# A change to a kernel

A Trainium2 kernel in raw Bass. Each change is traced through the code before it is run; then its result is given, and at the end why.

## The inputs

From the reference program:

~~~python
kernel_name = 'mk_recurrent_d1_jaxref_r8_1667d9'
~~~

The reference program's inputs, by name, type and shape:

~~~text
L0_attn_hidden_states: float32 [2, 1024, 256]
L0_attn_in_proj_w: float32 [1344, 256]
L0_attn_conv_w: float32 [768, 4]
L0_attn_conv_b: float32 [768]
L0_attn_dt_bias: float32 [64]
L0_attn_A_log: float32 [64]
L0_attn_D: float32 [64]
L0_attn_norm_w: float32 [512]
L0_attn_out_proj_w: float32 [256, 512]
L0_ffn_router_w: float32 [256, 8]
L0_ffn_gate_w: float32 [8, 256, 512]
L0_ffn_up_w: float32 [8, 256, 512]
L0_ffn_down_w: float32 [8, 512, 256]
~~~

## The kernel

This version passes the check below. Parts that the changes do not touch are left out, as marked.

~~~python
from contextlib import ExitStack
import concourse.bass as bass
import numpy as np
from concourse import mybir
FP32 = mybir.dt.float32
I32 = mybir.dt.int32
U32 = mybir.dt.uint32
ALU = mybir.AluOpType
ACT = mybir.ActivationFunctionType
AX = mybir.AxisListType
P = 128
BATCH, SEQ, DM = 2, 1024, 256
DIN, HEADS, HD, NST, KC = 512, 64, 8, 128, 4
EXPERTS, DFF = 8, 512
EPS = 1e-5
TOK = BATCH * SEQ
TILES = TOK // P
TB = SEQ // P
GT = 4
GROUPS = TILES // GT
GW = GT * P
QB = TB // GT
DK = DM // P
HB = DIN // P
XB = HB + 2
# ... lines 26 to 28 left out
XSLOTS = SUF + 1
M_PRE, M_NEXT, M_SAME = LEVELS - 1, LEVELS, LEVELS + 1
MAPS = LEVELS + 2
KF = DFF // P
# ... lines 33 to 38 stand in the diff
N_CONST = C_MASK + LEVELS - 1
D_BASE = 16
V_BIAS, V_ALOG, V_D = 0, HEADS, 2 * HEADS
LOG1P_DEGREE = 10
# ... lines 43 to 57 left out
def batch_steps():
    steps = []
# ... lines 60 to 62 left out
    cut = [0, 4, 7, 10]
    for u in range(TB):
        if u < 3:
            steps += [("conv", 1, i) for i in range(cut[u], cut[u + 1])]
        if u + 1 < TB:
# ... lines 68 to 84 stand in the diff
    STEPS, A_BATCH, D_BATCH = batch_steps()
    assert A_BATCH % RING == 0 and D_BATCH % RING == 0
    A_P1 = 4 * GROUPS
# ... lines 88 to 98 stand in the diff
            return ctx.enter_context(nc.sbuf_tensor(name, [P, cols], dt))
        def sem(name):
            return ctx.enter_context(nc.semaphore(name))
        CONST = sb("CONST", N_CONST * P)[:, :].rearrange("p (m t) -> p m t", m=N_CONST)
        W_MAIN = sb("W_MAIN", DK * 2 * (DIN + P))[:, :].rearrange("p (k n) -> p k n", k=DK)
# ... lines 104 to 110 left out
        DA = sb("DA", TILES * HEADS)
        PROB = sb("PROB", TILES)
        POS = sb("POS", TILES, U32)
        EXPERT_OF = sb("EXPERT_OF", NT + 1, I32)
        VARS = sb("VARS", TILES)
# ... lines 116 to 127 stand in the diff
            assert place[0] <= ARENA_COLS, place[0]
            return ARENA[:, at:at + cols]
        RAW = [part(KC - 1 + GW) for _ in range(2)]
        HIST = [part(XB * (KC - 1)).rearrange("p (b j) -> p b j", b=XB) for _ in range(2)]
# ... lines 132 to 139 stand in the diff
        ETOT = [part(HEADS) for _ in range(4)]
        E2 = [part(XSLOTS * HEADS).rearrange("p (l h) -> p l h", l=XSLOTS) for _ in range(2)]
        GM = [part((LEVELS - 1) * P).rearrange("p (l t) -> p l t", l=LEVELS - 1) for _ in range(2)]
        GD = part(2)
# ... lines 144 to 149 left out
        HG = [part(DIN).rearrange("p (b t) -> p b t", b=HB) for _ in range(2)]
        SQS = [part(P) for _ in range(2)]
        SQ = [part(DIN).rearrange("p (b t) -> p b t", b=HB) for _ in range(2)]
        S = part(DIN)
        S1 = part(DIN)
        BT = [part(P) for _ in range(2)]
# ... lines 156 to 162 stand in the diff
        STATS = part(TILES * 6).rearrange("p (t s) -> p t s", t=TILES)
        MV = part(TILES * 2).rearrange("p (t s) -> p t s", t=TILES)
        VE = part(TILES)
        RS = part(TILES)
        DTR = part(TILES * RW)
# ... lines 168 to 175 left out
        IOTAT, IOTATF = part(NT * EXPERTS), part(NT * EXPERTS)
        FIRST = part(TILES)
        CNTI, CNTS = part(EXPERTS).bitcast(I32), part(EXPERTS).bitcast(I32)
        CNTF, BASE128 = part(EXPERTS), part(EXPERTS)
        ENDS = [part(EXPERTS), part(EXPERTS)]
# ... lines 181 to 199 stand in the diff
            return [sem(n) for n in names.split()]
        a_written, a_moved, d_written, d_moved = sems("a_written a_moved d_written d_moved")
        dve_chain, pool_chain, act_chain = sems("dve_chain pool_chain act_chain")
        x_loaded = [sem(f"x_loaded{g}") for g in range(GROUPS)]
        consts_in, w_loaded, iota_made, zero_made, slots_zeroed = sems(
            "consts_in w_loaded iota_made zero_made slots_zeroed")
        var_ready, rstd_ready, xn_ready, xn_kept = sems("var_ready rstd_ready xn_ready xn_kept")
        abs_ready, u_ready, ea_ready, da_ready, sig_ready, hot_ready = sems(
            "abs_ready u_ready ea_ready da_ready sig_ready hot_ready")
        v_ready, rank_written, routed, scattered, w_out_scaled, taps_halved = sems(
            "v_ready rank_written routed scattered w_out_scaled taps_halved")
        conv_done, taps_done, tanh_done, hist_zero, state_zero = sems(
            "conv_done taps_done tanh_done hist_zero state_zero")
        e2_ready, x_scaled, s1_ready, y0_ready = sems("e2_ready x_scaled s1_ready y0_ready")
        w0_ready, hg_ready, sq_made, sq_ready, p_chain, y_chain = sems(
# ... lines 215 to 228 stand in the diff
        def odd(ap, lev):
            m = 1 << lev
            if len(ap.shape) == 2:
                return ap.rearrange("p (q o m) -> p q o m", o=2, m=m)[:, :, 1, :]
            return ap.rearrange("p b (q o m) -> p b q o m", o=2, m=m)[:, :, :, 1, :]
        BX, BG, BU, BH = ([BA[0], BD[0]], [BA[1], BD[1]], [BA[2], BD[2]], [BA[3], BD[3]])
# ... lines 235 to 240 left out
        tail_a = {u: a for kind, u, _, a, _ in STEPS if kind == "tail"}
# ... lines 242 to 244 left out
        def a_no(b, i):
            return b * A_BATCH + (A_P1 + i)
        def d_no(b, i):
            return b * D_BATCH + (D_BASE + i)
        def before(at, per_batch, u, back):
            return at[u - back] if u >= back else at[u - back + TB] - per_batch
        def cols_of(u):
            return slice((u % GT) * P, (u % GT + 1) * P)
        def heads_of(ap, b, u):
            return ap[:, bass.ds(b * (TB * HEADS) + u * HEADS, HEADS)]
# ... lines 255 to 261 stand in the diff
            sp.dma_start(HEADV[:, :], head_v[0:1, :].to_broadcast([P, 3 * HEADS])).then_inc(consts_in, 16)
            sp.dma_start(CONVC, conv_c.rearrange("p (b j) -> p b j", j=KC + 1)).then_inc(consts_in, 16)
            sp.dma_start(NORMC[:, :], norm_c).then_inc(consts_in, 16)
# ... lines 265 to 322 stand in the diff
            with pool.Fori(0, GROUPS) as g:
                pool.wait_ge(var_ready, g + 1)
                nc.gpsimd.tensor_tensor(out=RS[:, bass.ds(g * GT, GT)], in0=VE[:, bass.ds(g * GT, GT)],
                                        in1=MHALF[:, 0:GT], op=ALU.pow).then_inc(rstd_ready, 1)
            pool.wait_ge(routed, 1)
            pool.wait_ge(slots_zeroed, 16)
            pool.wait_ge(xn_kept, GROUPS)
            for t in range(TILES):
                pool.indirect_dma_start(
                    out=xs_dram, out_offset=bass.IndirectOffsetOnAxis(ap=POS[:, t:t + 1], axis=0),
                    in_=XN[:, t, :], in_offset=None).then_inc(scattered, 16)
            pool.wait_ge(scattered, 16 * TILES)
            pool.sem_inc(e2_ready, 2)
            pool.sem_inc(s1_ready, 2)
# ... lines 337 to 343 stand in the diff
                for kind, u, _, a0, d0 in STEPS:
                    if kind != "mid":
                        continue
                    par, q, tile = u % 2, u // GT, b * TB + u
                    dt = heads_of(DT, b, u)
                    pool.wait_ge(s1_ready, tile + 2)
                    pool.wait_ge(a_moved, a_no(b, pair_a[u - par] + 1) + (RING + 1))
                    nc.gpsimd.tensor_tensor(
                        out=E2[par], in0=E[par][:, 0:XSLOTS, 0, :],
                        in1=dt.unsqueeze(1).to_broadcast([P, XSLOTS, HEADS]), op=ALU.mult).then_inc(e2_ready, 1)
                    pool.wait_ge(e2_ready, tile + 3)
                    pool.wait_ge(a_moved, a_no(b, head_a[u]) + (RING + 1))
                    for slot in range(XSLOTS):
                        chunk = slot // 2 if slot < SUF else NEW
                        pool.wait_ge(d_moved, d_no(b, before(mid_d, D_BATCH, u, 2) + chunk) + (RING + 1))
                        nc.gpsimd.tensor_tensor(
                            out=XS[par][:, slot, :].rearrange("p (a h) -> p a h", a=HD),
                            in0=E2[par][:, slot, :].unsqueeze(1).to_broadcast([P, HD, HEADS]),
                            in1=XT[par].rearrange("p (a h) -> p a h", a=HD), op=ALU.mult).then_inc(x_scaled, 1)
                    pool.wait_ge(a_moved, a_no(b, turn_a[u] + 2) + (RING + 1))
                    pool.wait_ge(hg_ready, tile + 1)
                    nc.gpsimd.tensor_tensor(
                        out=Y[par], in0=XBC[q][:, 0:HB, cols_of(u)],
                        in1=ET[par][:, M_SAME, :].unsqueeze(1).to_broadcast([P, HB, P]),
                        op=ALU.mult).then_inc(y0_ready, 1)
# ... lines 369 to 371 left out
                        pool.wait_ge(d_moved, d_no(b, mid_d[u - 1] + NEW) + (RING + 1))
                    nc.gpsimd.tensor_tensor(
                        out=S1.rearrange("p (a h) -> p a h", a=HD), in0=S.rearrange("p (a h) -> p a h", a=HD),
                        in1=ETOT[u % 4].unsqueeze(1).to_broadcast([P, HD, HEADS]),
# ... lines 376 to 398 stand in the diff
                                         BA[h][:, :].rearrange("p (c k t) -> p c k t", c=2, k=DK), ACT.Copy)
                    for c in range(2):
                        ins = nc.scalar.activation(
                            XNT[:, :, bass.ds(g * GW + (2 * h + c) * P, P)],
                            BA[h][:, c * DM:(c + 1) * DM].rearrange("p (k t) -> p k t", k=DK), ACT.Copy)
                    ins.then_inc(a_moved, 1)
                for h in range(2):
                    act.wait_ge(a_written, g * 4 + (2 + h + 1))
                    nc.scalar.activation(DTR[:, bass.ds(g * (GT * RW) + 2 * h * RW, 2 * RW)],
                                         BA[2 + h][:, 0:2 * RW], ACT.Copy).then_inc(a_moved, 1)
            act.wait_ge(consts_in, 16 * 6)
            nc.scalar.activation(EA[:, :], HEADV[:, V_ALOG:V_ALOG + HEADS], ACT.Exp).then_inc(ea_ready, 1)
            act.wait_ge(a_moved, RING + A_P1)
            nc.scalar.activation(SIG.rearrange("p (t e) -> p t e", e=EXPERTS),
                                 DTR.rearrange("p (t c) -> p t c", c=RW)[:, :, HEADS:], ACT.Exp,
                                 scale=-1.0).then_inc(sig_ready, 1)
# ... lines 415 to 417 left out
            nc.scalar.activation(SP_U, SP_U, ACT.Exp, scale=-1.0).then_inc(u_ready, 1)
# ... lines 419 to 422 left out
            def conv_block(b, q, i, a0):
                par, blk = i % 2, i - HB
                bank = BA[a0 % RING]
                act.wait_ge(a_written, a_no(b, a0) + 1)
                act.wait_ge(conv_done, b * (QB * BLOCKS) + (q * BLOCKS + i + 1))
                if i < HB:
                    nc.scalar.activation(TH[par], bank[:, :], ACT.Tanh, scale=0.5)
                    nc.scalar.activation(GRAW[par], bank[:, :], ACT.Copy).then_inc(a_moved, 1)
# ... lines 431 to 433 left out
                else:
                    act.wait_ge(a_moved, a_no(b, conv_a[0, i]) + (RING + 1))
# ... lines 436 to 439 left out
                nc.scalar.activation(HIST[q][:, blk, :], bank[:, GW - (KC - 1):GW], ACT.Copy).then_inc(a_moved, 1)
            def conv_tanh(b, q, i):
                act.wait_ge(taps_done, b * (QB * XB) + (q * XB + i - HB + 1))
                nc.scalar.activation(TH[i % 2], ACC[i % 2], ACT.Tanh).then_inc(tanh_done, 1)
            with act.Fori(0, BATCH) as b:
                for kind, u, i, a0, d0 in STEPS:
# ... lines 446 to 452 left out
                    if kind == "pair":
                        act.wait_ge(e2_ready, tile + 2)
                        for j in range(2):
                            act.wait_ge(a_written, a_no(b, a0 + j) + 1)
# ... lines 457 to 461 left out
                            ins.then_inc(a_moved, 1)
                        act.wait_ge(a_written, a_no(b, a0 + 2) + 1)
# ... lines 464 to 469 left out
                        ins.then_inc(a_moved, 1)
                    if kind == "head":
                        act.wait_ge(s1_ready, tile + 1)
                        act.wait_ge(a_written, a_no(b, a0) + 1)
                        nc.scalar.activation(XT[par], BA[a0 % RING][:, :], ACT.Copy).then_inc(a_moved, 1)
                    if kind == "turn":
                        act.wait_ge(hg_ready, tile + 1)
                        for j in range(2):
                            act.wait_ge(a_written, a_no(b, a0 + j) + 1)
                            nc.scalar.activation(ET[par][:, 4 * j:4 * j + 4, :],
                                                 BA[(a0 + j) % RING][:, :].rearrange("p (l t) -> p l t", l=4),
                                                 ACT.Copy).then_inc(a_moved, 1)
                        act.wait_ge(a_written, a_no(b, a0 + 2) + 1)
# ... lines 483 to 521 stand in the diff
            with pe.Fori(0, GROUPS) as g:
                for h in range(2):
                    pe.wait_ge(a_moved, g * 4 + (h + 1))
# ... lines 525 to 530 left out
                for h in range(2):
                    pe.wait_ge(a_moved, g * 4 + (RING + h + 1))
# ... lines 533 to 542 left out
            with pe.Fori(0, BATCH) as b:
                for kind, u, i, a0, d0 in STEPS:
                    par, tile, q = u % 2, b * TB + u, u // GT
                    def bank_a(j):
                        pe.wait_ge(a_moved, a_no(b, a0 + j) + 1)
# ... lines 548 to 573 left out
                    if kind == "head":
                        pe.wait_ge(conv_done, b * (QB * BLOCKS) + (2 + (q + 1) * BLOCKS))
                        bank = bank_d(0)
                        nc.tensor.matmul(bank[:, 0:P], lhsT=XBC[q][:, HB, cols_of(u)],
                                         rhs=XBC[q][:, HB + 1, cols_of(u)], start=True, stop=True).then_inc(d_written, 1)
# ... lines 579 to 582 left out
                    if kind == "turn":
                        pe.wait_ge(a_moved, a_no(b, pair_a[u - par] + 2) + (RING + 1))
# ... lines 585 to 596 left out
                    if kind == "mid":
# ... lines 598 to 618 left out
                        pe.wait_ge(a_moved, a_no(b, turn_a[u] + 2) + (RING + 1))
                        nc.tensor.matmul(bank[:, :], lhsT=BT[par], rhs=XS[par][:, SUF, :], start=True,
                                         stop=True).then_inc(d_written, 1)
                    if kind == "tail":
                        bank = bank_a(0)
                        if u == 0:
                            pe.wait_ge(w_out_scaled, 1)
                        pe.wait_ge(hg_ready, tile + 3)
# ... lines 627 to 644 stand in the diff
                        ins = nc.tensor.matmul(bank[:, :], lhsT=FXT[par][:, j, :],
                                               rhs=WEXP_FLAT[:, bass.ds(e * WE + (at + j * DFF), DFF)],
                                               start=(j == 0), stop=(j == DK - 1))
                    ins.then_inc(full, 1)
            def hidden(k, par):
                pe.wait_ge(fh_ready, k + 1)
                for j in range(KF):
                    ins = nc.tensor.transpose(BH[par][:, j * P:(j + 1) * P], FH[par][:, j * P:(j + 1) * P], ident())
                ins.then_inc(fht_full, 1)
# ... lines 654 to 678 stand in the diff
            def link(ins):
                chain[0] += 1
                ins.then_inc(dve_chain, 1)
                dve.wait_ge(dve_chain, chain[0])
            def tt(out, a, b, op):
                return nc.vector.tensor_tensor(out=out, in0=a, in1=b, op=op)
# ... lines 685 to 695 stand in the diff
                    nc.vector.bn_aggr(MV[:, t, :], STATS[:, t, :]).then_inc(dve_chain, 1)
                chain[0] += GT
                dve.wait_ge(dve_chain, chain[0])
                nc.vector.tensor_scalar_add(VE[:, g * GT:(g + 1) * GT].unsqueeze(2), MV[:, g * GT:(g + 1) * GT, 1:2],
                                            EPS).then_inc(var_ready, 1)
            variances(0)
            for g in range(GROUPS):
                if g + 1 < GROUPS:
                    variances(g + 1)
                dve.wait_ge(rstd_ready, g + 1)
                if g > 0:
                    dve.wait_ge(xn_kept, g)
# ... lines 708 to 714 stand in the diff
                return ap.rearrange("p (t e) -> p t e", e=EXPERTS)
            def over_tiles(ap):
                return ap.unsqueeze(1).to_broadcast([P, TILES, EXPERTS])
            def over_experts(ap):
                return ap.unsqueeze(2).to_broadcast([P, TILES, EXPERTS])
# ... lines 720 to 731 stand in the diff
            tt(by_expert(HOT), over_tiles(IOTAF), over_experts(FIRST), ALU.is_equal).then_inc(hot_ready, 1)
            dve.wait_ge(a_moved, RING + A_P1)
            by_head = DTR.rearrange("p (t c) -> p t c", c=RW)[:, :, 0:HEADS]
            V = SP_V.rearrange("p (t h) -> p t h", h=HEADS)
            tt(V, by_head, HEADV[:, V_BIAS:V_BIAS + HEADS].unsqueeze(1).to_broadcast([P, TILES, HEADS]),
               ALU.add).then_inc(v_ready, 1)
# ... lines 738 to 769 left out
            nc.vector.tensor_copy(POS[:, :], POSF).then_inc(routed, 1)
# ... lines 771 to 779 left out
            nc.vector.scalar_tensor_tensor(
                out=DA[:, :].rearrange("p (t h) -> p t h", h=HEADS), in0=DT[:, :].rearrange("p (t h) -> p t h", h=HEADS),
                scalar=-1.0, in1=EA[:, :].unsqueeze(1).to_broadcast([P, TILES, HEADS]), op0=ALU.mult,
                op1=ALU.mult).then_inc(da_ready, 1)
            def taps(b, q, i):
                par, blk = i % 2, i - HB
                dve.wait_ge(a_moved, a_no(b, conv_a[q, i]) + (RING + 1))
                for j in range(KC - 2, -1, -1):
                    ins = nc.vector.scalar_tensor_tensor(out=ACC[par], in0=RAW[par][:, j:j + GW],
                                                         scalar=CONVC[:, blk, j:j + 1], in1=ACC[par],
                                                         op0=ALU.mult, op1=ALU.add)
                    if j > 0:
                        ins.then_inc(conv_chain, 1)
                        dve.wait_ge(conv_chain, b * (QB * XB * 2) + ((q * XB + blk) * 2 + (KC - 1 - j)))
                ins.then_inc(taps_done, 1)
            def conv_silu(b, q, i):
                dve.wait_ge(tanh_done, b * (QB * XB) + (q * XB + i - HB + 1))
                nc.vector.scalar_tensor_tensor(out=XBC[q][:, i - HB, :], in0=TH[i % 2], scalar=1.0, in1=ACC[i % 2],
                                               op0=ALU.add, op1=ALU.mult).then_inc(conv_done, 1)
            with dve.Fori(0, BATCH) as b:
                for kind, u, i, a0, d0 in STEPS:
# ... lines 801 to 811 left out
                    if kind == "head":
# ... lines 813 to 818 left out
                        tt(GM[par], bank[:, 0:P].unsqueeze(1).to_broadcast([P, LEVELS - 1, P]),
                           CONST[:, C_MASK:C_MASK + LEVELS - 1, :], ALU.mult).then_inc(d_moved, 1)
                        dve.wait_ge(gd_ready, (tile + 1) * 2)
                        dve.wait_ge(a_moved, a_no(b, pair_a[u - par] + 2) + (RING + 1))
# ... lines 823 to 826 left out
                        nc.vector.scalar_tensor_tensor(
                            out=W0[par].rearrange("p (r h) -> p r h", r=2), in0=dt, scalar=GD[:, 0:1],
                            in1=HEADV[:, V_D:V_D + HEADS].unsqueeze(1).to_broadcast([P, 2, HEADS]),
                            op0=ALU.mult, op1=ALU.add).then_inc(w0_ready, 1)
                    if kind == "mid":
                        dve.wait_ge(a_moved, a_no(b, turn_a[u] + 1) + (RING + 1))
# ... lines 833 to 836 left out
                        def scale(lev):
                            if lev == 0:
                                pairs = XBC[q][:, 0:HB, cols_of(u)].rearrange("p b (q o) -> p b q o", o=2)[:, :, :, 0]
                                decay = ET[par][:, M_NEXT, :].rearrange("p (q o) -> p q o", o=2)[:, :, 0]
                                tt(products(0).rearrange("p (b q) -> p b q", b=HB), pairs,
                                   decay.unsqueeze(1).to_broadcast([P, HB, 64]), ALU.mult).then_inc(p_chain, 1)
# ... lines 843 to 853 left out
                        def add(lev):
# ... lines 855 to 864 left out
                            tt(y, y, products(lev).rearrange("p (b q m) -> p b q m", b=HB, m=m),
                               ALU.add).then_inc(y_chain, 1)
# ... lines 867 to 872 left out
                        tt(PR[LEVELS % 3].rearrange("p (b t) -> p b t", b=HB),
                           BD[(d0 + OFF) % RING][:, :].rearrange("p (b t) -> p b t", b=HB),
                           ET[par][:, M_PRE, :].unsqueeze(1).to_broadcast([P, HB, P]), ALU.mult).then_inc(d_moved, 1)
# ... lines 876 to 878 left out
                        tt(Y[par], Y[par], PR[LEVELS % 3].rearrange("p (b t) -> p b t", b=HB), ALU.add).then_inc(y_chain, 1)
                        dve.wait_ge(d_written, b * D_BATCH + (d0 + NEW + 1))
                        dve.wait_ge(s1_ready, tile + 3)
                        tt(S, BD[(d0 + NEW) % RING][:, :], S1, ALU.add).then_inc(d_moved, 1)
# ... lines 883 to 920 stand in the diff
    def get(name):
        return np.ascontiguousarray(inputs[name])
    def by_p(a):
        return a.reshape(HEADS, HD, *a.shape[1:]).swapaxes(0, 1).reshape(a.shape)
    w_in = get("L0_attn_in_proj_w")
    gate, x, bc, dt = w_in[:DIN], w_in[DIN:2 * DIN], w_in[2 * DIN:2 * DIN + 2 * NST], w_in[2 * DIN + 2 * NST:]
    conv = np.concatenate([get("L0_attn_conv_w"), get("L0_attn_conv_b")[:, None]], axis=1)
    conv = np.concatenate([by_p(conv[:DIN]), conv[DIN:]])
# ... lines 929 to 948 left out
~~~

## The check

Each version is built for the chip and then run in the instruction-level simulator with its race detector on. The run must end, and the outputs must be finite and agree with the reference within bounds. A version can fail by a data race, a semaphore race, a deadlock, NaN or inf, wrong values, a read of memory that it has not written, or a refusal by the build. The simulator fills memory that was never written with NaN and refuses most reads of bytes that still belong to an earlier tile. The race detector takes semaphore waits and drains, with what follows from them, as order. Queue order serves between TensorE's matmuls and transposes, except in the row-tile case below; on another engine it does not order a compute instruction's write after an earlier compute instruction's read, whatever the distance. It also counts as data races, when nothing orders them, two engines on one PSUM bank and 32-partition quadrant, reads included; two matmuls from different row tiles of one tiling mode into one bank and quadrant; and two Pool instructions in which different Q7 cores both read or both write the same 16 partitions, the cores being counted from each operand's start partition. A wait on an engine's compute instruction covers its earlier compute instructions. Most reads of SBUF or PSUM bytes last written under another tensor's name are refused, padding included.

## Change 1, to the kernel above

~~~diff
--- before.py
+++ after.py
@@ -33,6 +33,7 @@
 NT = TILES + EXPERTS - 1
 WE = DK * DFF * 2 + KF * DM
 RW = HEADS + EXPERTS
+XW = DM + 2
 RING = 4
 C_ID, C_SUM, C_ONE, C_TRI, C_SHIFT = 0, 1, SLOTS + 1, SLOTS + 2, SLOTS + 3
 C_MASK = C_SHIFT + 1
@@ -68,17 +69,20 @@
             if u % 2 == 1:
                 steps.append(("pair", u + 1, 0))
             steps.append(("head", u + 1, 0))
+        if u > 0:
+            steps.append(("norm", u - 1, 0))
         steps.append(("mid", u, 0))
         if u + 1 < TB:
             steps.append(("turn", u + 1, 0))
         if u > 0:
             steps.append(("tail", u - 1, 0))
+    steps.append(("norm", TB - 1, 0))
     steps.append(("tail", TB - 1, 0))
     out, a, d = [], 0, 0
     for kind, x, i in steps:
         out.append((kind, x, i, a, d))
-        a += {"conv": 1, "pair": 3, "head": 1, "mid": 0, "turn": 3, "tail": 1}[kind]
-        d += {"conv": 0, "pair": 0, "head": 1, "mid": 5, "turn": 0, "tail": 0}[kind]
+        a += {"conv": 1, "pair": 3, "head": 1, "mid": 0, "turn": 3, "norm": 0, "tail": 1}[kind]
+        d += {"conv": 0, "pair": 0, "head": 1, "mid": 5, "turn": 0, "norm": 0, "tail": 0}[kind]
     return out, a, d
 def mixer_moe_kernel(nc, x_in, w_main, w_dr, conv_c, head_v, norm_c, w_out, w_gate, w_up, w_down,
                      consts, out):
@@ -88,11 +92,11 @@
     COEF = log1p_coefficients()
     x_dram = x_in.rearrange("(t p) d -> p t d", p=P)
     out_dram = out.rearrange("(t p) d -> p t d", p=P)
-    xs_dram = nc.dram_tensor("x_by_expert", [NT * P, DM], FP32).ap()
-    ys_dram = nc.dram_tensor("y_by_expert", [NT * P, DM], FP32).ap()
+    xs_dram = nc.dram_tensor("x_by_expert", [NT * P, XW], FP32).ap()
+    g_dram = nc.dram_tensor("gate_rows", [TOK + 1, DM], FP32).ap()
     o_dram = nc.dram_tensor("mixer_rows", [TOK, DM], FP32).ap()
     xs_tiles = xs_dram.rearrange("(t p) d -> p t d", p=P)
-    ys_tiles = ys_dram.rearrange("(t p) d -> p t d", p=P)
+    g_tiles = g_dram[0:TOK, :].rearrange("(t p) d -> p t d", p=P)
     o_tiles = o_dram.rearrange("(t p) d -> p t d", p=P)
     with ExitStack() as ctx:
         def sb(name, cols, dt=FP32):
@@ -116,12 +120,12 @@
         RNORM = sb("RNORM", TILES)
         MHALF = sb("MHALF", TILES)
         EA = sb("EA", HEADS)
-        ZERO = sb("ZERO", DM)[:, :]
-        ARENA_COLS = 37700
+        ZERO = sb("ZERO", XW)[:, :]
+        ARENA_COLS = 37650
         ARENA = sb("ARENA", ARENA_COLS)
-        EARLY = 0
+        EARLY = 3
         WEXP = ARENA[:, 0:EXPERTS * WE].rearrange("p (e c) -> p e c", e=EXPERTS)
-        place = [EARLY * WE]
+        place = [0]
         def part(cols):
             at = place[0]
             place[0] += cols
@@ -132,8 +136,12 @@
         ACC = [part(GW) for _ in range(2)]
         TH = [part(GW) for _ in range(2)]
         GRAW = [part(GW) for _ in range(2)]
-        XBC = [part(XB * GW).rearrange("p (b t) -> p b t", b=XB) for _ in range(QB)]
-        GATE = [part(HB * GW).rearrange("p (b t) -> p b t", b=HB) for _ in range(QB)]
+        XBC, GATE = [], []
+        for _ in range(QB):
+            XBC.append(part(XB * GW).rearrange("p (b t) -> p b t", b=XB))
+            GATE.append(part(HB * GW).rearrange("p (b t) -> p b t", b=HB))
+            if len(GATE) == 1:
+                assert place[0] >= EARLY * WE
         conv_end = place[0]
         XS = [part(XSLOTS * DIN).rearrange("p (l c) -> p l c", l=XSLOTS) for _ in range(2)]
         E = [part(SLOTS * P).rearrange("p (l r h) -> p l r h", l=SLOTS, r=2) for _ in range(2)]
@@ -156,7 +164,7 @@
         XT = [part(DIN) for _ in range(2)]
         O = [part(DM) for _ in range(2)]
         place[0] = conv_end
-        X = part(TILES * DM).rearrange("p (t d) -> p t d", d=DM)
+        X = part(TILES * XW).rearrange("p (t d) -> p t d", d=XW)
         XN = X
         XNS = part(GT * DM).rearrange("p (c d) -> p c d", c=GT)
         XTS = part(GT * DM).rearrange("p (c k t) -> p c k t", c=GT, k=DK)
@@ -181,19 +189,23 @@
         LE = part(NT * EXPERTS)
         EXF = part(NT)
         POSF = part(TILES)
+        IOTAK = part(TILES)
         place[0] = EXPERTS * WE
-        FX = [part(DM) for _ in range(2)]
+        FX = [part(XW) for _ in range(2)]
         FXT = [part(DM).rearrange("p (k t) -> p k t", k=DK) for _ in range(2)]
         FT = [part(DFF) for _ in range(2)]
         FG = [part(DFF) for _ in range(2)]
         FH = [part(DFF) for _ in range(2)]
         FHT = [part(DFF).rearrange("p (k t) -> p k t", k=KF) for _ in range(2)]
+        TZ = [part(DM) for _ in range(2)]
         FY = [part(DM) for _ in range(2)]
+        TOKENS = part(NT).bitcast(U32)
+        IDX_SEEN = part(1)
+        IDX = [part(1).bitcast(U32) for _ in range(2)]
         ZX = part(TILES * DM)
         ZO = XNT.rearrange("p k t -> p (k t)")
         place[0] = 0
         ZF = part(TILES * DM)
-        ZT = [part(GT * DM) for _ in range(2)]
         BA = [ctx.enter_context(nc.psum_tensor(f"BA{i}", [P, 512], FP32)) for i in range(RING)]
         BD = [ctx.enter_context(nc.psum_tensor(f"BD{i}", [P, 512], FP32)) for i in range(RING)]
         def sems(names):
@@ -215,14 +227,17 @@
             "w0_ready hg_ready sq_made sq_ready p_chain y_chain")
         conv_chain, gd_ready = sems("conv_chain gd_ready")
         o_stored = sems("o_stored0 o_stored1")
-        late_loaded = sem("late_loaded")
+        expert_loaded = [sem(f"expert_loaded{e}") for e in range(EXPERTS)]
+        experts_in = sem("experts_in")
         fx_loaded = sems("fx_loaded0 fx_loaded1")
         fy_stored = sems("fy_stored0 fy_stored1")
-        fxt_full, fxt_ready, fg_full, fu_full, ft_ready, fa_ready, fh_ready, fht_full, fht_ready, fy_full, fy_ready = sems(
-            "fxt_full fxt_ready fg_full fu_full ft_ready fa_ready fh_ready fht_full fht_ready fy_full fy_ready")
-        zx_loaded, zo_loaded, rn_var, rn_ready, zo_scaled, z_made, zt_ready, z_out, z_stored = sems(
-            "zx_loaded zo_loaded rn_var rn_ready zo_scaled z_made zt_ready z_out z_stored")
-        gathered = [sem(f"gathered{g}") for g in range(GROUPS)]
+        fxt_full, fxt_ready, fg_full, fu_full, ft_ready, fa_ready, fh_ready, fht_full, fht_ready, fy_full = sems(
+            "fxt_full fxt_ready fg_full fu_full ft_ready fa_ready fh_ready fht_full fht_ready fy_full")
+        tz_ready, fy_ready, token_kept, idx_made = sems("tz_ready fy_ready token_kept idx_made")
+        zx_loaded, zo_loaded, rn_var, rn_ready, zo_scaled, z_stored = sems(
+            "zx_loaded zo_loaded rn_var rn_ready zo_scaled z_stored")
+        zf_loaded = [sem(f"zf_loaded{g}") for g in range(GROUPS)]
+        z_made, z_out = ([sem(f"{n}{g}") for g in range(GROUPS)] for n in ("z_made", "z_out"))
         block = ctx.enter_context(nc.Block())
         def ident():
             return CONST[:, C_ID, :]
@@ -255,7 +270,7 @@
         @block.sync
         def _(sp):
             for g in range(GROUPS):
-                sp.dma_start(X[:, g * GT:(g + 1) * GT, :],
+                sp.dma_start(X[:, g * GT:(g + 1) * GT, 0:DM],
                              x_dram[:, g * GT:(g + 1) * GT, :]).then_inc(x_loaded[g], 16)
             sp.dma_start(CONST, consts.rearrange("p (m t) -> p m t", m=N_CONST)).then_inc(consts_in, 16)
             sp.dma_start(W_DR, w_dr.rearrange("(k p) n -> p k n", p=P)).then_inc(consts_in, 16)
@@ -265,58 +280,62 @@
             sp.dma_start(W_OUT, w_out.rearrange("(b p) n -> p b n", p=P)).then_inc(consts_in, 16)
             sp.dma_start(W_MAIN, w_main.rearrange("(k p) n -> p k n", p=P)).then_inc(w_loaded, 16)
             sp.wait_ge(zero_made, 1)
-            sp.dma_start(xs_tiles, ZERO.unsqueeze(1).to_broadcast([P, NT, DM])).then_inc(slots_zeroed, 16)
-            def load_expert(e, signal):
+            sp.dma_start(xs_tiles, ZERO.unsqueeze(1).to_broadcast([P, NT, XW])).then_inc(slots_zeroed, 16)
+            def load_expert(e):
+                signal = expert_loaded[e]
                 sp.dma_start(WEXP[:, e, 0:DK * DFF].rearrange("p (k n) -> p k n", k=DK),
                              w_gate[e].rearrange("(k p) n -> p k n", p=P)).then_inc(signal, 16)
                 sp.dma_start(WEXP[:, e, DK * DFF:2 * DK * DFF].rearrange("p (k n) -> p k n", k=DK),
                              w_up[e].rearrange("(k p) n -> p k n", p=P)).then_inc(signal, 16)
                 sp.dma_start(WEXP[:, e, 2 * DK * DFF:].rearrange("p (k n) -> p k n", k=KF),
                              w_down[e].rearrange("(k p) n -> p k n", p=P)).then_inc(signal, 16)
-            for e in range(EARLY):
-                load_expert(e, late_loaded)
             for par in range(2):
                 sp.sem_inc(o_stored[par], 16)
-            with sp.Fori(0, BATCH) as b:
+            def store_mixer(b, u):
+                sp.wait_ge(a_moved, a_no(b, tail_a[u]) + (RING + 1))
+                sp.dma_start(o_tiles[:, bass.ds(b * TB + u, 1), :], O[u % 2].unsqueeze(1)).then_inc(o_stored[u % 2], 16)
+            with sp.Fori(0, BATCH - 1) as b:
                 for u in range(TB):
-                    sp.wait_ge(a_moved, a_no(b, tail_a[u]) + (RING + 1))
-                    sp.dma_start(o_tiles[:, bass.ds(b * TB + u, 1), :],
-                                 O[u % 2].unsqueeze(1)).then_inc(o_stored[u % 2], 16)
+                    store_mixer(b, u)
+            for u in range(TB):
+                store_mixer(BATCH - 1, u)
+                if u == GT:
+                    sp.wait_ge(hg_ready, 2 + (BATCH - 1) * TB + GT)
+                    for e in range(EARLY):
+                        load_expert(e)
             for par in range(2):
                 sp.wait_ge(o_stored[par], 16 + 16 * (TILES // 2))
             sp.wait_ge(scattered, 16 * TILES)
-            for e in range(EARLY, EXPERTS):
-                load_expert(e, late_loaded)
             for k in range(2):
                 sp.dma_start(FX[k].unsqueeze(1), xs_tiles[:, k:k + 1, :]).then_inc(fx_loaded[k], 16)
-            sp.dma_start(ZO.rearrange("p (t d) -> p t d", d=DM), o_tiles).then_inc(zo_loaded, 16)
-            sp.dma_start(ZX.rearrange("p (t d) -> p t d", d=DM), x_dram).then_inc(zx_loaded, 16)
+            for e in range(EARLY, EXPERTS):
+                load_expert(e)
+            def load_x(k, par):
+                sp.wait_ge(fh_ready, k - 1)
+                sp.dma_start(FX[par].unsqueeze(1), xs_tiles[:, bass.ds(k, 1), :]).then_inc(fx_loaded[par], 16)
+            load_x(2, 0)
+            with sp.Fori(0, (NT - 3) // 2) as i:
+                for par in (1, 0):
+                    load_x(i * 2 + (4 - par), par)
             for par in range(2):
-                sp.sem_inc(fy_stored[par], 16)
-            def load_x(k, par):
-                sp.wait_ge(fxt_full, k - 1)
-                sp.dma_start(FX[par].unsqueeze(1), xs_tiles[:, bass.ds(k, 1), :]).then_inc(fx_loaded[par], 16)
-            def store_y(k, par):
-                sp.wait_ge(fy_ready, k + 3)
-                sp.dma_start(ys_tiles[:, bass.ds(k, 1), :], FY[par].unsqueeze(1)).then_inc(fy_stored[par], 16)
-            with sp.Fori(0, (NT - 3) // 2) as i:
-                for par in range(2):
-                    load_x(i * 2 + (2 + par), par)
-                    store_y(i * 2 + par, par)
-            load_x(NT - 1, (NT - 1) % 2)
-            for k in range(NT - 3, NT):
-                store_y(k, k % 2)
+                sp.wait_ge(fy_stored[par], 16 * ((NT + 1 - par) // 2))
             for g in range(GROUPS):
-                sp.wait_ge(z_out, g + 1)
+                sp.dma_start(ZF[:, g * GT * DM:(g + 1) * GT * DM].rearrange("p (t d) -> p t d", d=DM),
+                             g_tiles[:, g * GT:(g + 1) * GT, :]).then_inc(zf_loaded[g], 16)
+            for g in range(GROUPS):
+                sp.wait_ge(z_out[g], 1)
                 sp.dma_start(out_dram[:, g * GT:(g + 1) * GT, :],
                              ZX[:, g * GT * DM:(g + 1) * GT * DM].rearrange("p (t d) -> p t d", d=DM)).then_inc(z_stored, 16)
             sp.wait_ge(z_stored, 16 * GROUPS)
         @block.gpsimd
         def _(pool):
-            nc.gpsimd.memset(ZERO, 0.0).then_inc(zero_made, 1)
+            nc.gpsimd.memset(ZERO[:, 0:DM], 0.0)
+            nc.gpsimd.memset(ZERO[:, DM:DM + 1], float(TOK))
+            nc.gpsimd.memset(ZERO[:, DM + 1:XW], 0.0).then_inc(zero_made, 1)
             nc.gpsimd.memset(MHALF[:, :], -0.5)
             nc.gpsimd.iota(IOTA.bitcast(I32), pattern=[[1, EXPERTS]], base=-EXPERTS,
                            channel_multiplier=0)
+            nc.gpsimd.iota(IOTAK.bitcast(I32), pattern=[[P, TILES]], base=0, channel_multiplier=1)
             nc.gpsimd.iota(IOTAT.bitcast(I32).rearrange("p (t e) -> p t e", e=EXPERTS),
                            pattern=[[1, NT], [0, EXPERTS]], base=0, channel_multiplier=0).then_inc(iota_made, 1)
             pool.wait_ge(iota_made, 1)
@@ -337,7 +356,7 @@
             with pool.Fori(0, BATCH) as b:
                 pool.wait_ge(d_moved, d_no(b, 0) + RING)
                 pool.wait_ge(da_ready, 1)
-                zero = ZERO.unsqueeze(1).to_broadcast([P, DIN // DM, DM])
+                zero = ZERO[:, 0:DM].unsqueeze(1).to_broadcast([P, DIN // DM, DM])
                 nc.gpsimd.tensor_tensor(out=S.rearrange("p (r d) -> p r d", d=DM), in0=zero, in1=zero,
                                         op=ALU.add).then_inc(state_zero, 1)
                 nc.gpsimd.tensor_copy(HIST[1].rearrange("p b j -> p (b j)"), ZERO[:, 0:XB * (KC - 1)]).then_inc(hist_zero, 1)
@@ -376,23 +395,53 @@
                         op=ALU.mult).then_inc(s1_ready, 1)
             pool.wait_ge(rn_var, 1)
             nc.gpsimd.tensor_tensor(out=RNORM[:, :], in0=RNORM[:, :], in1=MHALF[:, :], op=ALU.pow).then_inc(rn_ready, 1)
+            for par in range(2):
+                pool.wait_ge(o_stored[par], 16 + 16 * (TILES // 2))
+            pool.dma_start(ZO.rearrange("p (t d) -> p t d", d=DM), o_tiles).then_inc(zo_loaded, 16)
+            pool.dma_start(ZX.rearrange("p (t d) -> p t d", d=DM), x_dram).then_inc(zx_loaded, 16)
+            for e in range(EXPERTS):
+                pool.wait_ge(expert_loaded[e], 3 * 16)
+                pool.sem_inc(experts_in, 1)
+            def scatter_y(k, par, stored):
+                if not isinstance(k, int) or k >= 2:
+                    pool.wait_ge(fy_stored[par], stored)
+                pool.wait_ge(token_kept, k + 1)
+                nc.gpsimd.tensor_copy(IDX[par], TOKENS[:, bass.ds(k, 1)]).then_inc(idx_made, 1)
+                pool.wait_ge(fy_ready, k + 5)
+                pool.wait_ge(idx_made, k + 1)
+                nc.gpsimd.tensor_copy(IDX_SEEN, ZERO[:, 0:1])
+                pool.indirect_dma_start(
+                    out=g_dram, out_offset=bass.IndirectOffsetOnAxis(ap=IDX[par], axis=0),
+                    in_=FY[par], in_offset=None).then_inc(fy_stored[par], 16)
+            HALF = NT // 4 * 2
+            for k in range(2):
+                scatter_y(k, k, 0)
+            with pool.Fori(1, HALF // 2) as i:
+                for par in range(2):
+                    scatter_y(i * 2 + par, par, i * 16)
             pool.wait_ge(rn_ready, 1)
             pool.wait_ge(zo_loaded, 16)
             nc.gpsimd.tensor_tensor(
                 out=ZO.rearrange("p (t d) -> p t d", d=DM), in0=ZO.rearrange("p (t d) -> p t d", d=DM),
                 in1=RNORM[:, :].unsqueeze(2).to_broadcast([P, TILES, DM]), op=ALU.mult).then_inc(zo_scaled, 1)
-            for par in range(2):
-                pool.wait_ge(fy_stored[par], 16 + 16 * ((NT + 1 - par) // 2))
-            for t in range(TILES):
-                pool.indirect_dma_start(
-                    out=ZF[:, t * DM:(t + 1) * DM], out_offset=None, in_=ys_dram,
-                    in_offset=bass.IndirectOffsetOnAxis(ap=POS[:, t:t + 1], axis=0)).then_inc(gathered[t // GT], 16)
+            with pool.Fori(HALF // 2, (NT - 1) // 2) as i:
+                for par in range(2):
+                    scatter_y(i * 2 + par, par, i * 16)
+            scatter_y(NT - 1, 0, 16 * ((NT - 1) // 2))
+            pool.wait_ge(zo_scaled, 1)
+            pool.wait_ge(zx_loaded, 16)
+            g = GROUPS - 1
+            cols = slice(g * GT * DM, (g + 1) * GT * DM)
+            pool.wait_ge(zf_loaded[g], 16)
+            nc.gpsimd.tensor_tensor(out=ZF[:, cols], in0=ZF[:, cols], in1=ZO[:, cols], op=ALU.mult).then_inc(z_made[g], 1)
+            pool.wait_ge(z_made[g], 1)
+            nc.gpsimd.tensor_tensor(out=ZX[:, cols], in0=ZX[:, cols], in1=ZF[:, cols], op=ALU.add).then_inc(z_out[g], 1)
         @block.scalar
         def _(act):
             act.sem_inc(a_moved, RING)
             with act.Fori(0, GROUPS) as g:
                 act.wait_ge(xn_ready, g + 1)
-                nc.scalar.activation(XN[:, bass.ds(g * GT, GT), :], XNS, ACT.Copy).then_inc(xn_kept, 1)
+                nc.scalar.activation(XN[:, bass.ds(g * GT, GT), 0:DM], XNS, ACT.Copy).then_inc(xn_kept, 1)
                 for h in range(2):
                     act.wait_ge(a_written, g * 4 + (h + 1))
                     nc.scalar.activation(XTS[:, 2 * h:2 * h + 2, :, :],
@@ -483,39 +532,49 @@
                         bank = BA[(a0 + 2) % RING]
                         nc.scalar.activation(BT[par], bank[:, 0:P], ACT.Copy)
                         nc.scalar.activation(ET[par][:, M_SAME, :], bank[:, P:2 * P], ACT.Copy).then_inc(a_moved, 1)
+                    if kind == "norm":
+                        act.wait_ge(hg_ready, tile + 3)
+                        act.wait_ge(sq_ready, tile + 1)
+                        nc.scalar.activation(SQ[par], HG[par], ACT.Square).then_inc(sq_made, 1)
                     if kind == "tail":
-                        act.wait_ge(hg_ready, tile + 3)
-                        nc.scalar.activation(SQ[par], HG[par], ACT.Square).then_inc(sq_made, 1)
                         act.wait_ge(a_written, a_no(b, a0) + 1)
                         act.wait_ge(o_stored[par], b * (8 * TB) + (16 * (u // 2) + 16))
                         nc.scalar.activation(VARS[:, bass.ds(tile, 1)], BA[a0 % RING][:, DM:DM + 1], ACT.Copy)
                         nc.scalar.activation(O[par], BA[a0 % RING][:, 0:DM], ACT.Copy).then_inc(a_moved, 1)
-            act.sem_inc(fy_ready, 2)
-            def front(k, par):
+            def gate(k, par):
+                act.wait_ge(fg_full, k + 1)
+                nc.scalar.activation(FT[par], BG[par][:, :], ACT.Tanh, scale=0.5)
+                nc.scalar.activation(FG[par], BG[par][:, :], ACT.Copy).then_inc(ft_ready, 1)
+            def turned(k, par):
                 act.wait_ge(fxt_full, k + 1)
                 nc.scalar.activation(FXT[par], BX[par][:, 0:DM].rearrange("p (k t) -> p k t", k=DK),
                                      ACT.Copy).then_inc(fxt_ready, 1)
-                act.wait_ge(fg_full, k + 1)
-                nc.scalar.activation(FT[par], BG[par][:, :], ACT.Tanh, scale=0.5)
-                nc.scalar.activation(FG[par], BG[par][:, :], ACT.Copy).then_inc(ft_ready, 1)
-            def back(k, par):
+            def hidden(k, par):
                 act.wait_ge(fht_full, k + 1)
                 nc.scalar.activation(FHT[par], BH[par][:, :].rearrange("p (k t) -> p k t", k=KF),
                                      ACT.Copy).then_inc(fht_ready, 1)
+            def output(k, par):
                 act.wait_ge(fy_full, k + 1)
-                act.wait_ge(fy_stored[par], (k - par) * 8 + 16)
-                nc.scalar.activation(FY[par], BX[par][:, DM:2 * DM], ACT.Copy).then_inc(fy_ready, 1)
-            front(0, 0)
-            with act.Fori(0, (NT - 1) // 2) as i:
-                front(i * 2 + 1, 1)
-                back(i * 2, 0)
-                front(i * 2 + 2, 0)
-                back(i * 2 + 1, 1)
-            back(NT - 1, (NT - 1) % 2)
-            for g in range(GROUPS):
-                act.wait_ge(z_made, g + 1)
-                nc.scalar.activation(ZT[g % 2], ZF[:, g * GT * DM:(g + 1) * GT * DM], ACT.Tanh,
-                                     scale=0.5).then_inc(zt_ready, 1)
+                nc.scalar.activation(TZ[par], BX[par][:, DM:2 * DM], ACT.Tanh, scale=0.5).then_inc(tz_ready, 1)
+            turned(0, 0)
+            gate(0, 0)
+            turned(1, 1)
+            gate(1, 1)
+            turned(2, 0)
+            hidden(0, 0)
+            with act.Fori(0, (NT - 3) // 2) as i:
+                for par in range(2):
+                    k = i * 2 + (2 + par)
+                    gate(k, par)
+                    turned(k + 1, 1 - par)
+                    hidden(k - 1, 1 - par)
+                    output(k - 2, par)
+            gate(NT - 1, 0)
+            hidden(NT - 2, 1)
+            output(NT - 3, 0)
+            hidden(NT - 1, 0)
+            output(NT - 2, 1)
+            output(NT - 1, 0)
         @block.tensor
         def _(pe):
             pe.wait_ge(consts_in, 16 * 6)
@@ -627,18 +686,20 @@
                         for blk in range(HB):
                             nc.tensor.matmul(bank[:, 0:DM], lhsT=HG[par][:, blk, :], rhs=W_OUT[:, blk, :],
                                              start=(blk == 0), stop=(blk == HB - 1))
-                        pe.wait_ge(sq_ready, tile + 1)
+                        pe.wait_ge(sq_ready, tile + 3)
                         nc.tensor.matmul(bank[:, DM:DM + 1], lhsT=SQS[par], rhs=CONST[:, C_ONE, 0:1], start=True,
                                          stop=True).then_inc(a_written, 1)
             pe.wait_ge(a_moved, RING + A_P1 + BATCH * A_BATCH)
             pe.wait_ge(d_moved, RING + D_BASE + BATCH * D_BATCH)
             def turn(k, par, loads):
                 pe.wait_ge(fx_loaded[par], loads)
+                pe.wait_ge(fy_ready, k + 1)
                 for j in range(DK):
                     ins = nc.tensor.transpose(BX[par][:, j * P:(j + 1) * P], FX[par][:, j * P:(j + 1) * P], ident())
                 ins.then_inc(fxt_full, 1)
             def gate_up(k, par):
                 e = pe.value_load(EXPERT_OF[0:1, bass.ds(k, 1)], min_val=0, max_val=EXPERTS - 1)
+                pe.wait_ge(experts_in, e + 1)
                 pe.wait_ge(fxt_ready, k + 1)
                 for at, bank, full in ((0, BG[par], fg_full), (DK * DFF, BU[par], fu_full)):
                     for j in range(DK):
@@ -654,25 +715,30 @@
             def down(k, par):
                 e = pe.value_load(EXPERT_OF[0:1, bass.ds(k, 1)], min_val=0, max_val=EXPERTS - 1)
                 pe.wait_ge(fht_ready, k + 1)
-                pe.wait_ge(fy_ready, k + 1)
                 for j in range(KF):
                     ins = nc.tensor.matmul(BX[par][:, DM:2 * DM], lhsT=FHT[par][:, j, :],
                                            rhs=WEXP_FLAT[:, bass.ds(e * WE + (2 * DK * DFF + j * DM), DM)],
                                            start=(j == 0), stop=(j == KF - 1))
                 ins.then_inc(fy_full, 1)
-            pe.wait_ge(late_loaded, 16 * 3 * EXPERTS)
             turn(0, 0, 16)
             gate_up(0, 0)
-            with pe.Fori(0, (NT - 1) // 2) as i:
-                for par in (1, 0):
-                    k = i * 2 + (2 - par)
-                    pe.wait_ge(fy_ready, k + 1)
-                    turn(k, par, i * 16 + (16 if par else 32))
+            turn(1, 1, 16)
+            gate_up(1, 1)
+            turn(2, 0, 32)
+            hidden(0, 0)
+            with pe.Fori(0, (NT - 3) // 2) as i:
+                for par in range(2):
+                    k = i * 2 + (2 + par)
                     gate_up(k, par)
+                    turn(k + 1, 1 - par, i * 16 + (32 if par == 0 else 48))
                     hidden(k - 1, 1 - par)
-                    down(k - 1, 1 - par)
-            hidden(NT - 1, (NT - 1) % 2)
-            down(NT - 1, (NT - 1) % 2)
+                    down(k - 2, par)
+            gate_up(NT - 1, 0)
+            hidden(NT - 2, 1)
+            down(NT - 3, 0)
+            hidden(NT - 1, 0)
+            down(NT - 2, 1)
+            down(NT - 1, 0)
         @block.vector
         def _(dve):
             chain = [0]
@@ -685,11 +751,12 @@
             dve.sem_inc(d_moved, RING + D_BASE)
             dve.sem_inc(conv_done, 2)
             dve.sem_inc(hg_ready, 2)
+            dve.sem_inc(sq_ready, 2)
             def variances(g):
                 tiles = range(g * GT, (g + 1) * GT)
                 dve.wait_ge(x_loaded[g], 16)
                 for t in tiles:
-                    nc.vector.bn_stats(STATS[:, t, :], X[:, t, :]).then_inc(dve_chain, 1)
+                    nc.vector.bn_stats(STATS[:, t, :], X[:, t, 0:DM]).then_inc(dve_chain, 1)
                 for t in tiles:
                     chain[0] += 1
                     dve.wait_ge(dve_chain, chain[0])
@@ -708,7 +775,7 @@
                     dve.wait_ge(a_moved, g * 4 + 2)
                 for c in range(GT):
                     t = g * GT + c
-                    ins = nc.vector.tensor_scalar(XNS[:, c, :], X[:, t, :], MV[:, t, 0:1], RS[:, t:t + 1],
+                    ins = nc.vector.tensor_scalar(XNS[:, c, :], X[:, t, 0:DM], MV[:, t, 0:1], RS[:, t:t + 1],
                                                   ALU.subtract, ALU.mult)
                 ins.then_inc(xn_ready, 1)
             def by_expert(ap):
@@ -720,12 +787,14 @@
             dve.wait_ge(consts_in, 16 * 6)
             nc.vector.tensor_scalar(CONVC, CONVC, 0.5, None, ALU.mult).then_inc(taps_halved, 1)
             dve.wait_ge(iota_made, 1)
+            nc.vector.tensor_copy(XN[:, :, DM:DM + 1], IOTAK.bitcast(I32).unsqueeze(2))
             link(nc.vector.tensor_copy(IOTAF, IOTA.bitcast(I32)))
             link(nc.vector.tensor_copy(IOTATF, IOTAT.bitcast(I32)))
             dve.wait_ge(sig_ready, 1)
             link(nc.vector.tensor_scalar_add(SIG, SIG, 1.0))
             link(nc.vector.reciprocal(SIG, SIG))
             link(nc.vector.reduce_max(PROB[:, :], by_expert(SIG), AX.X))
+            nc.vector.tensor_scalar(XN[:, :, DM + 1:XW], PROB[:, :].unsqueeze(2), 0.5, None, ALU.mult)
             link(tt(by_expert(R1), by_expert(SIG), over_experts(PROB[:, :]), ALU.is_equal))
             link(tt(by_expert(R2), by_expert(R1), over_tiles(IOTAF), ALU.mult))
             link(nc.vector.tensor_reduce(FIRST, by_expert(R2), AX.X, ALU.min))
@@ -883,38 +952,49 @@
                         dve.wait_ge(y_chain, (tile + 1) * Y_TILE)
                         dve.wait_ge(a_moved, a_no(b, before(tail_a, A_BATCH, u, 2)) + (RING + 1))
                         tt(HG[par], Y[par], GATE[q][:, :, cols_of(u)], ALU.mult).then_inc(hg_ready, 1)
-                    if kind == "tail":
+                    if kind == "norm":
                         dve.wait_ge(sq_made, tile + 1)
+                        dve.wait_ge(a_moved, a_no(b, before(tail_a, A_BATCH, u, 2)) + (RING + 1))
                         nc.vector.tensor_reduce(SQS[par], SQ[par].rearrange("p b t -> p t b"), AX.X,
                                                 ALU.add).then_inc(sq_ready, 1)
             dve.wait_ge(a_moved, RING + A_P1 + BATCH * A_BATCH)
             nc.vector.tensor_scalar(RNORM[:, :], VARS[:, :], 16 * 0.25 / DIN, 16 * EPS, ALU.mult, ALU.add).then_inc(rn_var, 1)
+            dve.sem_inc(fy_ready, 4)
             def expert_half(k, par):
                 dve.wait_ge(ft_ready, k + 1)
                 nc.vector.scalar_tensor_tensor(out=FG[par], in0=FT[par], scalar=1.0, in1=FG[par],
                                                op0=ALU.add, op1=ALU.mult).then_inc(fa_ready, 1)
+                nc.vector.tensor_copy(TOKENS[:, bass.ds(k, 1)], FX[par][:, DM:DM + 1]).then_inc(token_kept, 1)
                 dve.wait_ge(fu_full, k + 1)
                 dve.wait_ge(fa_ready, k + 1)
-                tt(FH[par], BU[par][:, :], FG[par], ALU.mult).then_inc(fh_ready, 1)
+                nc.vector.scalar_tensor_tensor(out=FH[par], in0=BU[par][:, :], scalar=FX[par][:, DM + 1:XW], in1=FG[par],
+                                               op0=ALU.mult, op1=ALU.mult).then_inc(fh_ready, 1)
+            def expert_output(k, par, stored):
+                dve.wait_ge(tz_ready, k + 1)
+                if not isinstance(k, int) or k >= 2:
+                    dve.wait_ge(fy_stored[par], stored)
+                nc.vector.scalar_tensor_tensor(out=FY[par], in0=TZ[par], scalar=1.0, in1=BX[par][:, DM:2 * DM],
+                                               op0=ALU.add, op1=ALU.mult).then_inc(fy_ready, 1)
             expert_half(0, 0)
-            with dve.Fori(0, (NT - 1) // 2) as i:
-                expert_half(i * 2 + 1, 1)
-                expert_half(i * 2 + 2, 0)
-            nc.vector.tensor_scalar(PROB[:, :], PROB[:, :], 0.5, None, ALU.mult).then_inc(dve_chain, 1)
-            chain[0] += 1
-            dve.wait_ge(dve_chain, chain[0])
+            expert_half(1, 1)
+            for k in range(2):
+                expert_half(k + 2, k)
+                expert_output(k, k, 0)
+            with dve.Fori(1, (NT - 3) // 2) as i:
+                for par in range(2):
+                    expert_half(i * 2 + (2 + par), par)
+                    expert_output(i * 2 + par, par, i * 16)
+            expert_half(NT - 1, 0)
+            for k in range(NT - 3, NT):
+                expert_output(k, k % 2, (k // 2) * 16)
             dve.wait_ge(zx_loaded, 16)
             dve.wait_ge(zo_scaled, 1)
-            for g in range(GROUPS):
+            for g in range(GROUPS - 1):
                 cols = slice(g * GT * DM, (g + 1) * GT * DM)
-                dve.wait_ge(gathered[g], 16 * GT)
-                z = ZF[:, cols]
-                tt(z.rearrange("p (t d) -> p t d", d=DM), z.rearrange("p (t d) -> p t d", d=DM),
-                   PROB[:, g * GT:(g + 1) * GT].unsqueeze(2).to_broadcast([P, GT, DM]), ALU.mult).then_inc(z_made, 1)
-                dve.wait_ge(zt_ready, g + 1)
-                link(nc.vector.scalar_tensor_tensor(out=z, in0=ZT[g % 2], scalar=1.0, in1=z, op0=ALU.add, op1=ALU.mult))
-                link(tt(z, z, ZO[:, cols], ALU.mult))
-                tt(ZX[:, cols], ZX[:, cols], z, ALU.add).then_inc(z_out, 1)
+                dve.wait_ge(zf_loaded[g], 16)
+                tt(ZF[:, cols], ZF[:, cols], ZO[:, cols], ALU.mult).then_inc(z_made[g], 1)
+                dve.wait_ge(z_made[g], 1)
+                tt(ZX[:, cols], ZX[:, cols], ZF[:, cols], ALU.add).then_inc(z_out[g], 1)
 def kernel(**inputs):
     import concourse.bacc as bacc
     from concourse.bass_utils import run_bass_kernel_spmd
~~~

### Trace

1. The diff in order.
   - XW = 258 is added. A "norm" step moves the square and its sum ahead of "mid", adding no banks.
   - DRAM: xs_dram is widened and g_dram has 2049 rows. ys_dram goes.
   - Arena: EARLY = 3, XBC and GATE are interleaved, and IOTAK, TZ, TOKENS and IDX are added. ARENA_COLS falls by 50.
   - Semaphores: expert_loaded[e], experts_in, tz_ready, token_kept, idx_made, zf_loaded, z_made[g] and z_out[g].
   - SP: early expert loads in batch 1, expert order, load_x on fh_ready, ZF loads.
   - Pool: constants, the experts_in relay, scatter_y, the last group's finish.
   - ACT, PE, DVE: a deeper expert pipeline over BX, BG, BU, BH. `down` loses its fy_ready wait.

2. Early weights. WE = 2048 + 1024 = 3072, so three experts take columns 0 to 9216. RAW 1030, HIST 36, ACC, TH and GRAW 1024 each, XBC[0] 3072 and GATE[0] 2048 total 9258, so the new assert holds. Are those buffers dead at the load? SP first waits for the tail u = 4 of batch 1, then `hg_ready, 2 + (BATCH - 1) * TB + GT` = 14. The initial 2 plus 12 tiles means tile 11 (u = 3) has its HG, the last read of GATE[0]. The conv steps of q = 1 are all placed at u < 3, before those points. PE and Pool reads of XBC[0] feed HG through d_written and y0_ready. This closes.

3. Space. The expert part is 24576 + 516 + 512 + 4096 + 1024 + 26 + 4096 = 34846, below 37650. The mixer part's total has left-out terms and cannot be formed. ZERO grows by 2 columns against 50 fewer in the arena.

4. Payload columns. IOTAK holds t*128 + p; DVE copies it as numbers into XN column 256 and 0.5*PROB into column 257, after the link on PROB. The scatter waits `routed`, a later DVE increment, so both are covered. Padding rows carry 2048 and 0.0 from ZERO, and g_dram has row 2048. Every operand is SBUF fp32 or int32, except those in PSUM; two DVE instructions of the expert loop have one PSUM input each, which is legal.

5. norm. With sq_ready starting at 2, ACT's `sq_ready, tile + 1` means the sum of tile - 2 is done before SQ[par] is overwritten. DVE waits for the tail two tiles back before writing SQS[par]. PE's `sq_ready, tile + 3` asks for this tile's sum. Counts agree.

6. Scatter. fy_ready starts at 4, so output k brings it to k + 5, the value scatter_y waits for. At k = 2, `fy_stored[0]` ≥ 16 shows scatter 0 done before IDX[0] is rewritten; at k = 22 the value is 176 = 16*11. Padding rows of neighbouring tiles may both write row 2048 with two DMAs in flight. The Trainium skill's DMA page says, of an index repeated within one DMA, that each duplicate's write goes out on its own and one lands; row 2048 is never read, so values survive. Whether the detector counts runtime indices here is not settled by the code, so this stays a possible fault only.

7. Expert loop, BG, BU, BH, FH, FHT. NT = 23; PE runs k = 2..21. gate_up(k) waits fxt_ready k + 1, and ACT does turned(k) after gate(k-1), so BG[par] is free of gate(k-2). BU[par] was read by expert_half(k-2), awaited in hidden(k-2) one trip before. hidden(k-1) overwrites BH after fht_ready of k-3 was awaited in down(k-3). FHT is rewritten after fht_full k+1, which follows down(k-2) on PE. All close.

8. Expert loop, BX. Bank BX[par] holds the transposes in columns 0:256 and the down product in 256:512. Readers of the product are ACT, `nc.scalar.activation(TZ[par], BX[par][:, DM:2 * DM], ACT.Tanh` and then DVE, `in1=BX[par][:, DM:2 * DM]` in expert_output. The question is what holds down(k-2) until expert_output(k-4) has read the same columns. `down` now waits only `fht_ready, k + 1`. In a middle trip, k = 10, down(8) writes BX[0]; turn(10), issued in the k = 9 trip, waited fy_ready ≥ 11, which is 7 outputs, 0 to 6. Output 6 is the previous user, so this closes. First trip: down(0) has no earlier product.

9. The same question after the loop. The last turn is turn(22) in the k = 21 trip, waiting fy_ready ≥ 23, that is outputs 0..18. Then down(19), and afterwards gate_up(22), hidden(21), down(20), hidden(22), down(21), down(22).
   - down(21) reuses BX[1] after down(19). hidden(22) waits fh_ready ≥ 23, which is expert_half(22). DVE runs `expert_half(NT - 1, 0)` after the loop's last expert_output(19), so output 19 is read. Closed.
   - down(22) reuses BX[0] after down(20). Its wait is fht_ready ≥ 23, from ACT hidden(22). ACT does output(20) just before hidden(22), so ACT's tanh read is covered.
   - DVE's expert_output(20) comes after expert_half(22), and nothing after expert_half(22) on DVE is waited for by PE. ACT's hidden(22) waits fht_full 23, which comes from PE hidden(22), which waits expert_half(22), not output 20. No turn(24) exists to supply fy_ready ≥ 25.

10. So PE's down(22) writes BX[0][:, 256:512] and DVE's read of those columns for tile 20 are unordered: a write after a read across engines and a PE-write against DVE-read in one bank and all quadrants. expert_output(20) moreover waits `fy_stored[0]` ≥ 160, the store of tile 18, which can delay it further. The PSUM page of the Trainium skill says such an overlap is not arbitrated and raises PSUM_COLLISION.

11. TZ meets the same hole: ACT's output(22) writes TZ[0] after fy_full 23 from down(22), while DVE's output(20) may still read TZ[0]. For output(21), the chain through hidden(22) covers TZ[1].

12. Remaining places. load_x(k) waits fh_ready k - 1, which covers FX readers of tile k - 2: PE's transposes precede, and token copy and scale sit on DVE at or before that increment. ZF loads wait all scatters, counts 16*12 and 16*11, so expert weights beneath are dead. The finish uses one z_made and z_out per group with a single incrementer each. No wait cycle appears: outputs depend on scatters two tiles back, and scatters only on outputs.

13. Weighing: the missing order at down(22) does not depend on inputs and lies on no covered chain; the row-2048 scatter is only possible. Both are of one kind. Forecast: the race detector stops this version on BX[0] (and TZ[0]) at the pipeline's drain.

Verdict before the run: it fails with a data race (chance of passing: 7 in 100).

### Result

The version failed with a data race.

~~~text
RaceCondition: Single-core race (core 0)
WRITE(gate_rows) without proper synchronization with prior op WRITE(gate_rows) that updates fy_stored1 to 160, but this WRITE only waited on fy_stored1 >= 144. Both are SDMA packets (numbered per (queue, engine) ring, over the whole run, in the order their producers registered them): prior is packets on SWDGE queue 0 (qPoolDynamic) engines 11,12,13,14,15 (#37 on engine 0); current is packets on SWDGE queue 0 (qPoolDynamic) engines 0,1,2,3,4,5,6,7,8,9,10,11,12,13,14,15 (#38 on engine 0): the two DMAs spray these bytes over their engines differently (or the simulator does not know which engine m [cut]
Prior Instruction I-790 :  PL DMACopy out=[dt.float32@gate_rows_set:[[256, 2049], [1, 256]]] in=[dt.float32@ARENA_set+30468:[[37650, 128], [1, 256]], dt.uint32@ARENA_set+30749:[[37650, 128], [1, 1]], R[Pool_last_index_788]] queue=qPoolDynamic mode=Copy oob_is_err=True cce_op=AluOpType.bypass single_packet=False ant_dge_precooked=False  update:S[fy_stored1]+=16
Current Instruction I-771 :  PL DMACopy out=[dt.float32@gate_rows_set:[[256, 2049], [1, 256]]] in=[dt.float32@ARENA_set+30212:[[37650, 128], [1, 256]], dt.uint32@ARENA_set+30748:[[37650, 128], [1, 1]], R[Pool_last_index_769]] queue=qPoolDynamic mode=Copy oob_is_err=True cce_op=AluOpType.bypass single_packet=False ant_dge_precooked=False  update:S[fy_stored0]+=16
~~~

## Trying a fix

Step 6's possible fault is real: scatter 19's WRITE(gate_rows) brings fy_stored1 to 160, while scatter 20 has only 144 behind it; the message is cut. Each scatter must await its neighbour's full count. Steps 9 to 11's missing order at down(22) needs a fy_ready wait.

~~~diff
--- before.py
+++ after.py
@@ -411,4 +411,6 @@
                 pool.wait_ge(idx_made, k + 1)
                 nc.gpsimd.tensor_copy(IDX_SEEN, ZERO[:, 0:1])
+                if not isinstance(k, int) or k >= 1:
+                    pool.wait_ge(fy_stored[1 - par], stored + 16 * par)
                 pool.indirect_dma_start(
                     out=g_dram, out_offset=bass.IndirectOffsetOnAxis(ap=IDX[par], axis=0),
@@ -716,4 +718,5 @@
                 e = pe.value_load(EXPERT_OF[0:1, bass.ds(k, 1)], min_val=0, max_val=EXPERTS - 1)
                 pe.wait_ge(fht_ready, k + 1)
+                pe.wait_ge(fy_ready, k + 3)
                 for j in range(KF):
                     ins = nc.tensor.matmul(BX[par][:, DM:2 * DM], lhsT=FHT[par][:, j, :],
~~~

Scatter 1 waits for 16, scatter 19 for 160 on fy_stored0, scatter 20 for 160 on fy_stored1 and scatter 22 for 176, so row 2048 has one writer at a time. The wait k + 3 asks for outputs 0 to k - 2; inside the loop turn already implies it, and down(22) gains output 20 for BX[0] and TZ[0]. Neither wait depends on later work, so no cycle appears. The remaining risk is a fault in the finish that the stop hid. Chance of passing: 87 in 100.

The patched version passed the check.

The run confirms that the patched version passes the check; it was not run on a chip. The new `fy_stored[1 - par]` wait cures the reported fault, and gives up any overlap of neighbouring scatters, even for tiles without padding rows. A separate dump row for each parity would be another repair. No run tested the wait in `down` alone. "one writer at a time" holds between DMAs only: within a tile, several partitions may write row 2048.

## Why change 1 failed

The deciding rule is in the message and on the DMA page of the Trainium skill: two DMAs that write the same bytes are ordered by a wait on the first one's completion semaphore, not by their queue. Before the change, `store_y` wrote tile k to its own rows of `ys_tiles`, so neighbouring stores shared no bytes and parity semaphores sufficed.

That row 2048 is the overlap is likely. If so, only the checker objects: `g_tiles` stops at `TOK`, so nothing reads that row, and real tokens have distinct rows.

The trace in hindsight. The forecast of failure was reached by a wrong cause. Step 13 expected "the race detector stops this version on BX[0] (and TZ[0])"; it stopped on gate_rows, tiles 19 and 20. Step 6 had that pair's mechanism ("with two DMAs in flight") but left it open; the result shows that the detector does report such a pair.

Steps 9 to 11 still name a genuine missing order: no wait of down(22) covers output 20. No run showed the detector reporting it. The patched version lacks this fault: at k = 22, `pe.wait_ge(fy_ready, k + 3)` asks for 25, which is outputs 0 to 20.

Step 12 is false in "scatters only on outputs": `scatter_y` also waits on `token_kept`, `idx_made` and earlier stores. Step 4's "Every operand is SBUF fp32 or int32" is not exact either: `TOKENS` and `IDX` are bitcast to `U32`, which has no part in this fault.

To carry over. When a scatter sends all padding rows to one dump row, check that any two scatters that may write that row are ordered, here by a wait for the earlier one's full count; waits on a scatter's own parity semaphore alone leave neighbouring scatters unordered.
